# A change to a kernel

A Trainium2 kernel in raw Bass. Each change is traced through the code before it is run; then its result is given, and at the end why.

## The inputs

From the reference program:

~~~python
kernel_name = 'mk_decoder_preln_d1_seqx_r8_2d7449'
~~~

The reference program's inputs, by name, type and shape:

~~~text
x: float32 [2, 256, 512]
ctx_4096: float32 [2, 512, 512]
L0_attn_norm_w: float32 [512]
L0_attn_in_proj_w: float32 [18560, 512]
L0_attn_conv_w: float32 [10240, 4]
L0_attn_conv_b: float32 [10240]
L0_attn_dt_bias: float32 [128]
L0_attn_A_log: float32 [128]
L0_attn_Dp: float32 [128]
L0_attn_gnorm_w: float32 [8192]
L0_attn_out_proj_w: float32 [512, 8192]
L0_xattn_x1_scale: float32 [1]
L0_xattn_x1_zp: float32 [1]
L0_xattn_x2_scale: float32 [1]
L0_xattn_x2_zp: float32 [1]
L0_ffn_W_up: float32 [512, 512]
L0_ffn_gate_w: float32 [4, 512]
L0_ffn_expert_bias: float32 [4]
L0_ffn_lora_A: float32 [4, 8, 512]
L0_ffn_lora_B: float32 [4, 512, 8]
~~~

## The kernel

This version passes the check below. Parts that the changes do not touch are left out, as marked.

~~~python
from contextlib import ExitStack
import numpy as np
import concourse.bass as bass
from concourse import mybir
P = 128
D_MODEL = 512
KT = D_MODEL // P
TOK = 512
BLK = TOK // P
SEQS, SEQ = 2, 256
GROUPS = 8
PAIRS = 8
# ... lines 13 to 16 left out
WRING = 3
LEAD = 2
RING = 4
HALF = PAIRS // 2
TAPS = 4
PAD_TILES = 4
ROW = 32
# ... lines 24 to 38 left out
def decoder_program(nc, x, w_in, conv_tab, d_tab, gn_tab, nw_tab, dtb_tab, alog_tab, w_out, ctx_in,
# ... lines 40 to 43 left out
    with ExitStack() as stack:
        def sem(name):
            return stack.enter_context(nc.semaphore(name))
# ... lines 47 to 49 left out
        def put(name, shape, dt, at=None):
            size = int(np.prod(shape[1:])) * (2 if dt == BF16 else 4)
            where = top[0] if at is None else at[0]
            t = nc.alloc_sbuf_tensor_at(name, shape, dt, offset=where)
            place[name] = where
            if at is None:
                top[0] = where + (size + 31) // 32 * 32
            else:
                at[0] = where + (size + 31) // 32 * 32
            return t
        acc = put("acc", [P, BLK, D_MODEL], F32)
# ... lines 61 to 63 left out
        ones_f = put("ones_f", [P, 2], F32)
        half_f = put("half_f", [P, BLK], F32)
        ones_r = put("ones_r", [ROW + 2, P], F32R)
# ... lines 67 to 71 left out
        dt_all = put("dt_all", [P, BLK, P], F32)
        dtd_all = put("dtd_all", [P, SEQS, P], F32)
# ... lines 74 to 82 left out
        mv = put("mv", [P, BLK, 2], F32)
        var_e = put("var_e", [P, BLK], F32)
        rstd_t = put("rstd_t", [P, BLK], F32)
# ... lines 86 to 104 left out
        cacc = put("cacc", [P, 2, SEQS, SEQ], F32)
        th = put("th", [P, 2, TOK], F32)
        thg = put("thg", [P, TOK], F32)
        wo_raw = put("wo_raw", [P, 2, D_MODEL], F32)
        h_hi = put("h_hi", [P, KT, TOK], F32R)
        h_lo = put("h_lo", [P, KT, TOK], F32R)
        w_raw = put("w_raw", [P, WRING, D_MODEL], F32)
        w_hi = put("w_hi", [P, WRING, D_MODEL], F32R)
        w_lo = put("w_lo", [P, WRING, D_MODEL], F32R)
# ... lines 114 to 118 left out
        at = [place["y_hi"]]
        xt = put("xt", [P, BLK, D_MODEL], F32, at)
        hs = put("hs", [P, BLK, D_MODEL], F32, at)
        wdt_raw = put("wdt_raw", [P, D_MODEL], F32, at)
# ... lines 123 to 128 stand in the diff
        dt_h = put("dt_h", [P, TOK], F32, at)
        ac_h = put("ac_h", [P, TOK], F32, at)
        acs_h = put("acs_h", [P, TOK], F32, at)
        acs_hi = put("acs_hi", [P, TOK], F32R, at)
        acs_lo = put("acs_lo", [P, TOK], F32R, at)
        dtd_h = put("dtd_h", [P, SEQS, P], F32, at)
        one_row = put("one_row", [P, P], F32, at)
        nw = put("nw", [P, KT], F32, at)
        dtb = put("dtb", [P, 1], F32, at)
        alog = put("alog", [P, 1], F32, at)
        neg_a = put("neg_a", [P, 1], F32, at)
        ms_e = put("ms_e", [P, BLK], F32, at)
        rms = put("rms", [P, BLK], F32, at)
        both = put("both", [P, BLK], F32, at)
        assert at[0] <= top[0]
        at = [place["h_hi"]]
# ... lines 145 to 154 left out
        at = [place["hid"]]
# ... lines 156 to 158 left out
        at = [place["decay"]]
# ... lines 160 to 170 left out
        ps_p = [stack.enter_context(nc.psum_tensor(f"ps_p{i}", [P, TOK], F32)) for i in range(2)]
        ps_a = stack.enter_context(nc.psum_tensor("ps_a", [P, 2, TOK], F32))
        ps_t = stack.enter_context(nc.psum_tensor("ps_t", [P, TOK], F32))
        ps_y = stack.enter_context(nc.psum_tensor("ps_y", [P, TOK], F32))
        ps_o = stack.enter_context(nc.psum_tensor("ps_o", [P, TOK], F32))
        ps_x = stack.enter_context(nc.psum_tensor("ps_x", [P, TOK], F32))
        x_in = [sem(f"x_in{b}") for b in range(BLK)]
        tabs_in = sem("tabs_in")
# ... lines 179 to 186 left out
        pool_pre = sem("pool_pre")
        vec_pre = sem("vec_pre")
        act_pre = sem("act_pre")
        pe_pre = sem("pe_pre")
# ... lines 191 to 194 left out
        conved = sem("conved")
        conv_tanh = sem("conv_tanh")
        silu_made = sem("silu_made")
        gate_tanh = sem("gate_tanh")
        gate_made = sem("gate_made")
        conv_tab_set = sem("conv_tab_set")
# ... lines 201 to 260 left out
            return (g + (u + by) // PAIRS, (u + by) % PAIRS)
        def exists(last, u, by):
# ... lines 263 to 280 stand in the diff
            return 3 + 2 * u
        def conv_of(t):
            return t if t < 2 else 1 + t // 2
        def free_slot(g, u):
            return O_CREDIT + 2 * BLK * g - (BLK if u < HALF else 0)
        def turn_bank(k):
# ... lines 287 to 294 stand in the diff
                past(sp, w_lo_made, TILES * p + t - WRING + 1)
                sp.dma_start(w_raw[:, t % WRING, :],
                             w_in[bass.ds(TILES * p + t, 1)].rearrange("o p d -> p (o d)")
                             ).then_inc(w_in_s[t % WRING], 16)
# ... lines 299 to 309 left out
            for b in range(BLK):
                sp.dma_start(xt[:, b], x_blocks[:, b]).then_inc(x_in[b], 16)
            sp.dma_start(wdt_raw[:], w_in[TILES * GROUPS]).then_inc(wdt_in, 16)
            for dst, src in ((nw, nw_tab), (dtb, dtb_tab), (alog, alog_tab), (conv_all, conv_tab)):
                sp.dma_start(dst[:], src).then_inc(tabs_in, 16)
            for t in range(WRING):
                load_w(0, t)
# ... lines 317 to 345 stand in the diff
            def weights_ahead(g, u, i):
                p, v = following(g, u, LEAD)
                t = hid_tile(v) + i - (1 if u == 6 else 0)
                return p, t + 5
            run_steps(sp, step)
            sp.wait_ge(proj_made, TILES * GROUPS)
            sp.wait_ge(w_lo_made, TILES * GROUPS + 2)
            for s_w in range(WRING):
                sp.wait_ge(w_in_s[s_w], 16 * ((TILES * GROUPS + 4 - s_w) // WRING + 1))
# ... lines 355 to 358 left out
            sp.wait_ge(y_made, CREDIT + PAIRS * GROUPS)
            sp.dma_start(lb[:], lora_b).then_inc(ffn_in, 16)
            for b in range(BLK):
                sp.wait_ge(out_made, b + 1)
                sp.dma_start(out_blocks[:, b], acc[:, b, :]).then_inc(stored, 16)
            sp.wait_ge(stored, 16 * BLK)
        @block.gpsimd
        def _(pool):
            nc.gpsimd.memset(half_f[:], -0.5).then_inc(pool_pre, 1)
            for i, ap in enumerate((ident, ident_bf, mask_bf)):
                nc.gpsimd.memset(ap[:], 0.0).then_inc(pool_pre, 1)
            nc.gpsimd.memset(ones_f[:], 1.0).then_inc(pool_pre, 1)
            nc.gpsimd.memset(one_row[:], 1.0).then_inc(pool_pre, 1)
            pool.wait_ge(pool_pre, 6)
            for ap in (ident, ident_bf):
                nc.gpsimd.affine_select(out=ap[:], in_=ap[:], compare_op=ALU.not_equal, fill=1.0, base=0,
                                        pattern=[[-1, P]], channel_multiplier=1).then_inc(pool_pre, 1)
            nc.gpsimd.affine_select(out=mask_bf[:], in_=mask_bf[:], compare_op=ALU.is_ge, fill=MASKED,
                                    base=0, pattern=[[0, BLK], [1, P]],
                                    channel_multiplier=-1).then_inc(pool_pre, 1)
            pool.sem_inc(cdec_made, CREDIT)
            pool.sem_inc(y_lo_made, CREDIT)
            pool.wait_ge(vec_pre, V_VAR)
# ... lines 382 to 387 stand in the diff
                pool.wait_ge(e_made, PAIRS * g + u + 1)
                pool.wait_ge(y_made, CREDIT + PAIRS * g + u - 1)
                for h in range(2):
                    ins = nc.gpsimd.tensor_tensor(c_dec[:, u % 2, h], eacs[:, u % 2, h], c_cur[:], ALU.mult)
                ins.then_inc(cdec_made, 1)
            def low_part(g, u):
                pool.wait_ge(y_hi_made, PAIRS * g + u + 1)
                pool.wait_ge(o_made, free_slot(g, u))
                nc.gpsimd.tensor_tensor(y_lo[:, u, :], yg[:, u % 2, :], y_hi[:, u, :].bitcast(F32),
                                        ALU.subtract).then_inc(y_lo_made, 1)
# ... lines 398 to 401 left out
            c_decayed(0, 0)
            def step(g, u, last, first):
# ... lines 404 to 410 stand in the diff
            for i in range(2 * SEQS):
                s = slice(2 * (i % SEQS), 2 * (i % SEQS) + 2)
                pool.wait_ge(var_set, i + 1)
                nc.gpsimd.tensor_tensor(rstd_t[:, s], var_e[:, s], half_f[:, 0:2],
                                        ALU.pow).then_inc(rstd_set, 1)
        @block.scalar
# ... lines 417 to 424 stand in the diff
                act.wait_ge(w_in_s[t % WRING], 96 * p + 16 * (t // WRING + 1))
# ... lines 426 to 446 stand in the diff
                i = conv_of(t)
                act.wait_ge(conved, 3 * (CONVS * p + i) + 3)
                nc.scalar.activation(th[:, i % 2, :], cacc[:, i % 2].rearrange("c b t -> c (b t)"),
                                     ACT.Tanh).then_inc(conv_tanh, 1)
# ... lines 451 to 457 stand in the diff
                nc.scalar.activation(
                    eacs[:, u % 2], ps_a[:].rearrange("n h (b c i) -> n h b c i", b=SEQS, c=2)[:, :, :, 1, :],
                    ACT.Exp).then_inc(e_made, 1)
            def exp_decay(g, u):
# ... lines 462 to 465 left out
                for h in range(2):
                    for b in range(BLK):
                        ins = nc.scalar.activation(
                            decay[:, u % 2, h, b * P:(b + 1) * P], ps_a[:, h, b * P:(b + 1) * P], ACT.Exp,
                            bias=nacs_g[:, b, 2 * u + h:2 * u + h + 1])
                ins.then_inc(l_made, 1)
            def keep_state(g, u):
                act.wait_ge(state_made, CREDIT + PAIRS * g + u + 1)
                act.wait_ge(y_made, CREDIT + PAIRS * g + u - 1)
                nc.scalar.copy(prev[:, u % 2], ps_x[:, 0:2 * P].rearrange("n (b c) -> n b c", b=SEQS)
                               ).then_inc(prev_made, 1)
            def high_and_square(g, u):
                act.wait_ge(yg_made, PAIRS * g + u + 1)
                act.wait_ge(o_made, free_slot(g, u))
                nc.scalar.activation(y_hi[:, u, :], yg[:, u % 2, :], ACT.Copy).then_inc(y_hi_made, 1)
                act.wait_ge(ysum_made, CREDIT + PAIRS * g + u - 1)
                nc.scalar.activation(ysq[:, u % 2, :], yg[:, u % 2, :], ACT.Square).then_inc(ysq_made, 1)
            def hi_part_out(g, u):
# ... lines 484 to 487 left out
                nc.scalar.activation(wo_hi[:, u, :], wo_raw[:, u % 2, :], ACT.Copy,
                                     scale=gn_g[:, u:u + 1]).then_inc(wo_hi_made, 1)
# ... lines 490 to 496 left out
                nc.scalar.copy(c_cur[:], c_t[:].rearrange("n (b c i) -> n b c i", b=SEQS, c=2)[:, :, 1, :]
                               ).then_inc(c_copied, 1)
# ... lines 499 to 536 stand in the diff
                    exp_rows(*nxt)
                hi_part_out(g, u)
                if ahead:
                    hi_part(p, hid_tile(v) + 2 if u != 6 else 3)
                if u == 6 and not last:
                    tanh_conv(g + 1, 0)
                if near:
                    exp_decay(*nxt)
                if u == 7 and near:
                    keep_bc(nxt[0])
                high_and_square(g, u)
                if u == 6 and ahead:
                    tap(p, 1)
# ... lines 550 to 557 stand in the diff
                    hi_part(p, hid_tile(v) + 3)
# ... lines 559 to 565 stand in the diff
                if u == 5 and not last:
                    hi_part(g + 1, 2)
                    act.wait_ge(conv_tab_set, g + 2)
                    tap(g + 1, 0)
# ... lines 570 to 575 left out
            for s in range(SEQS):
                for k in range(KT):
                    act.wait_ge(n_turned, KT * s + k + 1)
                    nc.scalar.copy(n_tt[:, k, 2 * s * P:2 * (s + 1) * P],
                                   turn_bank(k)[:, 0:2 * P]).then_inc(n_kept, 1)
        @block.tensor
        def _(pe):
# ... lines 583 to 586 left out
            def three(bank, stat_hi, stat_lo, mov_hi, mov_lo, first, last):
                nc.tensor.matmul(bank, stat_hi, mov_hi, start=first, stop=False)
                nc.tensor.matmul(bank, stat_lo, mov_hi, start=False, stop=False)
# ... lines 590 to 601 stand in the diff
            for k in range(KT):
                pe.wait_ge(vec_pre, V_HLO + k)
                ins = three(ps_x[:], wdt_hi[:, k * P:(k + 1) * P], wdt_lo[:, k * P:(k + 1) * P],
                            h_hi[:, k, :], h_lo[:, k, :], k == 0, k == KT - 1)
# ... lines 606 to 612 stand in the diff
                elif t == 2:
                    past(pe, conved, 3 * (CONVS * p + 1))
                elif t == 3:
                    past(pe, conved, 3 * (CONVS * p + 2))
                elif t % 2 == 0:
                    pe.wait_ge(conved, 3 * (CONVS * p + conv_of(t)))
                else:
                    pe.wait_ge(gate_made, PAIRS * p + t // 2 - 1)
# ... lines 621 to 627 stand in the diff
                past(pe, hcd_made, PAIRS * g + u)
                if u == 0:
# ... lines 630 to 635 left out
            def spread(g, u):
                pe.wait_ge(rows_in[u % 2], 32 * HALF * g + 32 * (u // 2 + 1))
                past(pe, l_made, PAIRS * g + u)
                for h in range(2):
                    r = slice(ROW * h, ROW * h + 2)
                    ins = nc.tensor.matmul(ps_a[:, h, :], ones_r[r, :], rows[r, u % 2, :], start=True, stop=True)
                ins.then_inc(acs_spread, 1)
            def add_mask(g, u):
                pe.wait_ge(e_made, PAIRS * g + u + 1)
                for h in range(2):
                    ins = nc.tensor.matmul(ps_a[:, h, :], ident_bf[:],
                                           mask_bf[:].rearrange("j b i -> j (b i)"),
                                           start=False, stop=True, skip_group_check=True)
                ins.then_inc(acs_masked, 1)
            def states(g, u):
                pe.wait_ge(hcd_made, PAIRS * g + u + 1)
                if u == 0:
                    pe.wait_ge(cb_kept, g + 1)
                    pe.wait_ge(btok_made, g + 1)
                else:
                    pe.wait_ge(prev_made, CREDIT + PAIRS * g + u)
                if u == 1:
                    past(pe, ss_kept, g)
                for b in range(SEQS):
                    ins = nc.tensor.matmul(ps_x[:, b * P:(b + 1) * P], b_tok[:, b, :],
                                           hcd[:, u % 2, b, :], start=True, stop=True)
                ins.then_inc(state_made, 1)
# ... lines 663 to 702 left out
            def out_half(g, half, b):
                if b == 0:
                    pe.wait_ge(y_lo_made, CREDIT + PAIRS * g + HALF * (half + 1))
                    pe.wait_ge(wo_lo_made, CREDIT + PAIRS * g + HALF * (half + 1))
# ... lines 707 to 719 left out
            pe.wait_ge(vec_pre, V_ACS)
            for b in range(BLK):
                ins = nc.tensor.transpose(ps_y[:, b * P:(b + 1) * P], acs_h[:, b * P:(b + 1) * P], ident[:])
            ins.then_inc(pe_pre, 1)
# ... lines 724 to 745 stand in the diff
                    spread(*nxt)
# ... lines 747 to 753 stand in the diff
                elif near:
                    turn_hid(*nxt)
                if u == 6 and ahead:
                    project(p, 1)
                if ahead:
# ... lines 759 to 771 stand in the diff
                if u == 5 and not last:
                    project(g + 1, 0)
            run_steps(pe, step)
# ... lines 775 to 849 left out
        def _(dve):
            pre = [0]
            def mark(ins):
                ins.then_inc(vec_pre, 1)
                pre[0] += 1
                return pre[0]
# ... lines 856 to 861 left out
            for b in range(BLK):
                dve.wait_ge(vec_pre, b + 1)
                mark(nc.vector.bn_aggr(mv[:, b, :], stats[:, b, :]))
# ... lines 865 to 874 stand in the diff
            mark(nc.vector.tensor_tensor(both[:], both[:], mv[:, :, 1], ALU.mult))
            dve.wait_ge(vec_pre, pre[0])
# ... lines 877 to 890 stand in the diff
            def conv_table(p):
                past(dve, conved, 3 * CONVS * p)
                nc.vector.tensor_copy(conv_g[:], conv_all[:, bass.ds(p, 1)].rearrange(
                    "c o u k -> c (o u) k")).then_inc(conv_tab_set, 1)
                dve.wait_ge(conv_tab_set, p + 1)
            conv_table(0)
            def lo_part(p, t):
                dve.wait_ge(w_hi_made, TILES * p + t + 1)
# ... lines 899 to 956 stand in the diff
                    dst = cacc[:, i % 2, :, j:SEQ]
                    nc.vector.scalar_tensor_tensor(
                        out=dst, in0=src[:, :, 0:SEQ - j], scalar=conv_g[:, i, TAPS - 1 - j:TAPS - j],
                        in1=dst, op0=ALU.mult, op1=ALU.add).then_inc(conved, 1)
            def silu(p, t):
                i = conv_of(t)
                dve.wait_ge(conv_tanh, CONVS * p + i + 1)
                dst = hid[:, (i - 2) % RING, :] if i >= 2 else (b_t, c_t)[i][:]
                if i == 1:
                    past(dve, c_copied, p)
                nc.vector.scalar_tensor_tensor(
                    out=dst, in0=th[:, i % 2, :], scalar=1.0, in1=cacc[:, i % 2].rearrange("c b t -> c (b t)"),
                    op0=ALU.add, op1=ALU.mult).then_inc(silu_made, 1)
# ... lines 970 to 976 stand in the diff
                dve.wait_ge(y_made, CREDIT + PAIRS * g + u - 1)
                src = ps_t[:].rearrange("t (b h c) -> t b h c", b=BLK, h=2)
                heads = slice(2 * u, 2 * u + 2)
# ... lines 980 to 988 left out
            def mix(g, u):
# ... lines 990 to 993 left out
                nc.vector.tensor_tensor(m, m, cb[:].rearrange("j b i -> j (b i)").unsqueeze(1).to_broadcast(
                    [P, 2, TOK]), ALU.mult).then_inc(m_made, 1)
            def gated(g, u):
                dve.wait_ge(y_made, CREDIT + PAIRS * g + u + 1)
                nc.vector.scalar_tensor_tensor(out=y1[:], in0=hid[:, u % RING, :], scalar=d_g[:, u:u + 1],
                                               in1=ps_y[:], op0=ALU.mult, op1=ALU.add).then_inc(y1_made, 1)
# ... lines 1000 to 1004 left out
            def add_squares(g, u):
# ... lines 1006 to 1009 left out
                else:
                    dve.wait_ge(ysum_made, CREDIT + PAIRS * g + u)
                    ins = nc.vector.tensor_tensor(ysum[:], ysum[:], ysq[:, u % 2, :], ALU.add)
# ... lines 1013 to 1023 left out
            def add_out(g, b):
# ... lines 1025 to 1030 left out
                nc.vector.scalar_tensor_tensor(
                    out=acc[:, b, :], in0=o_part[:, b, :], scalar=rstd_g[:, b:b + 1],
                    in1=acc[:, b, :], op0=ALU.mult, op1=ALU.add).then_inc(o_added, 1)
            def keep_cb(g):
                dve.wait_ge(cb_made, g + 1)
                nc.vector.tensor_copy(cb[:].rearrange("j b i -> j (b i)"), ps_x[:]).then_inc(cb_kept, 1)
            def head_tables(g):
                h = bass.ds(HEADS * g, HEADS)
                nc.vector.tensor_copy(nacs_g[:], nacs_all[:, :, h])
                nc.vector.tensor_copy(dt_g[:], dt_all[:, :, h])
                nc.vector.tensor_copy(dtd_g[:], dtd_all[:, :, h]).then_inc(head_tabs, 1)
                dve.wait_ge(head_tabs, g + 1)
            def out_tables(g):
                past(dve, y1_made, PAIRS * g)
                dve.wait_ge(wo_lo_made, CREDIT + PAIRS * g)
                nc.vector.tensor_copy(d_g[:], d_all[:, bass.ds(g, 1)].rearrange("c o u -> c (o u)"))
# ... lines 1047 to 1094 stand in the diff
                    silu_gate(*nxt)
                if u == 6 and not last:
                    lo_part(g + 1, 2)
                    conv(g + 1, 0)
                if u == 0:
                    out_tables(g)
                lo_part_out(g, u)
# ... lines 1102 to 1108 stand in the diff
                elif near:
                    tokens_hid(*nxt)
                if u == 6 and not last:
# ... lines 1112 to 1118 left out
                    lo_part(p, 4)
                if ahead:
                    conv(p, hid_tile(v))
# ... lines 1122 to 1128 stand in the diff
                if last and u >= 6:
                    context_levels(u - 6)
            done = [0]
# ... lines 1132 to 1147 left out
            def scales():
                dve.wait_ge(proj_made, TILES * GROUPS)
                dve.wait_ge(w_lo_made, TILES * GROUPS + 2)
                dve.wait_ge(w_in_s[(TILES * GROUPS + 4) % WRING], 16 * ((TILES * GROUPS + 4) // WRING + 1))
# ... lines 1152 to 1259 left out
            for s in range(SEQS):
                dve.wait_ge(zm_turned, s + 1)
                nc.vector.tensor_copy(zm_t[:, 2 * s:2 * s + 2].rearrange("z b t -> z (b t)"),
                                      ps_p[1][0:LORA, 2 * s * P:2 * (s + 1) * P]).then_inc(zmt_kept, 1)
                for b in (2 * s, 2 * s + 1):
                    dve.wait_ge(f_made, b + 1)
# ... lines 1266 to 1282 stand in the diff
    from concourse.bass_utils import run_bass_kernel_spmd as run
    a = {k: np.asarray(v) for k, v in inputs.items()}
    d_inner = GROUPS * PAIRS * P
# ... lines 1286 to 1296 left out
    conv = np.concatenate([a["L0_attn_conv_w"], a["L0_attn_conv_b"][:, None]], axis=1)
# ... lines 1298 to 1329 left out
~~~

## The check

Each version is built for the chip and then run in the instruction-level simulator with its race detector on. The run must end, and the outputs must be finite and agree with the reference within bounds. A version can fail by a data race, a semaphore race, a deadlock, NaN or inf, wrong values, a read of memory that it has not written, or a refusal by the build. The simulator fills memory that was never written with NaN and refuses most reads of bytes that still belong to an earlier tile.

## Change 1, to the kernel above

~~~diff
--- before.py
+++ after.py
@@ -123,6 +123,7 @@
         wdt_hi = put("wdt_hi", [P, D_MODEL], F32R, at)
         wdt_lo = put("wdt_lo", [P, D_MODEL], F32R, at)
         dtx = put("dtx", [P, TOK], F32, at)
+        dt_abs = put("dt_abs", [P, TOK], F32, at)
         ex = put("ex", [P, TOK], F32, at)
         zz = put("zz", [P, 2, TOK], F32, at)
         poly = put("poly", [P, TOK], F32, at)
@@ -263,18 +264,14 @@
             return not last or u + by < PAIRS
         def run_steps(eng, step):
             for u in range(HALF):
-                step(0, u, False, u)
+                step(0, u, False, True)
             with eng.Fori(0, GROUPS - 1) as g:
                 for u in range(HALF, PAIRS):
-                    step(g, u, False, None)
+                    step(g, u, False, False)
                 for u in range(HALF):
-                    step(g + 1, u, False, None)
+                    step(g + 1, u, False, False)
             for u in range(HALF, PAIRS):
-                step(GROUPS - 1, u, True, None)
-        def projects(u, last, first):
-            return exists(last, u, LEAD) and (first is None or u + LEAD >= RING)
-        def finishes(u, last, first):
-            return exists(last, u, LEAD - 1) and (first is None or u - 1 + LEAD >= RING)
+                step(GROUPS - 1, u, True, False)
         def hid_tile(u):
             return 2 + 2 * u
         def gate_tile(u):
@@ -287,8 +284,13 @@
             return ps_t if k % 2 == 0 else ps_y
         def turn_bank_bf(k):
             return turn_bank(k)[:, 0:TOK // 2].bitcast(BF16)
+        def bank_of(p, t):
+            if isinstance(p, int) and p == 0 and t in (2, 3):
+                return (ps_o, ps_x)[t - 2]
+            return ps_p[t % 2]
         last_group = GROUPS - 1
         block = stack.enter_context(nc.Block())
+        h_banks = [ps_t, ps_y, ps_o, ps_a[:, 0, :]]
         @block.sync
         def _(sp):
             def load_w(p, t):
@@ -317,29 +319,27 @@
             for dst, src in ((d_all, d_tab), (gn_all, gn_tab)):
                 sp.dma_start(dst[:], src).then_inc(tabs_in, 16)
             sp.dma_start(cst[:], consts.to_broadcast([P, 8])).then_inc(tabs_in, 16)
-            load_w(0, 3)
-            load_w(0, 4)
+            for t in range(WRING, 2 + 2 * LEAD + WRING):
+                load_w(0, t)
             sp.wait_ge(vec_pre, V_ACS_SPLIT)
             for i, part in enumerate((acs_hi, acs_lo)):
                 sp.dma_start(acs_rows[i].rearrange("q h t -> (q h) t"), part[:].bitcast(F32)
                              ).then_inc(rows_out, 16)
-            load_w(0, 5)
-            load_w(0, 6)
             sp.wait_ge(rows_out, 32)
             load_rows(0, 0)
             load_rows(0, 1)
-            for t in range(2, 2 + 2 * RING):
-                load_w(0, t + 5)
             load_wo(0, 0)
             load_wo(0, 1)
+            for t in range(2 + 2 * LEAD + WRING, 2 + 2 * LEAD + 5):
+                load_w(0, t)
             def step(g, u, last, first):
                 if exists(last, u, 2):
                     load_rows(*following(g, u, 2))
-                if projects(u, last, first):
+                if exists(last, u, LEAD):
                     load_w(*weights_ahead(g, u, 0))
                 if exists(last, u, 2):
                     load_wo(*following(g, u, 2))
-                if projects(u, last, first):
+                if exists(last, u, LEAD):
                     load_w(*weights_ahead(g, u, 1))
                     if u == 5 and not last or u == 6:
                         load_w(*weights_ahead(g, u, 2))
@@ -382,6 +382,10 @@
             nc.gpsimd.tensor_tensor(rstd_t[:], var_e[:], half_f[:], ALU.pow).then_inc(pool_pre, 1)
             pool.wait_ge(vec_pre, V_MS)
             nc.gpsimd.tensor_tensor(rms[:], ms_e[:], half_f[:], ALU.pow).then_inc(pool_pre, 1)
+            for b in range(BLK):
+                pool.wait_ge(act_pre, A_HS + b)
+                nc.gpsimd.tensor_tensor(acc[:, b, :], acc[:, b, :], xt[:, b, :], ALU.add
+                                        ).then_inc(pool_pre, 1)
             def c_decayed(g, u):
                 if u == 0:
                     pool.wait_ge(c_copied, g + 1)
@@ -404,7 +408,7 @@
                 if exists(last, u, 1):
                     c_decayed(*following(g, u, 1))
                 low_part(g, u)
-                if u == 0 and first is None:
+                if u == 0 and not first:
                     norm(g - 1)
             run_steps(pool, step)
             norm(last_group)
@@ -417,8 +421,6 @@
         def _(act):
             act.sem_inc(ysq_made, CREDIT)
             act.sem_inc(prev_made, CREDIT)
-            act.wait_ge(tabs_in, 16 * 7)
-            nc.scalar.activation(neg_a[:], alog[:], ACT.Exp).then_inc(act_pre, 1)
             act.wait_ge(wdt_in, 16)
             nc.scalar.activation(wdt_hi[:], wdt_raw[:], ACT.Copy).then_inc(act_pre, 1)
             def hi_part(p, t):
@@ -426,21 +428,29 @@
                 past(act, proj_made, TILES * p + t - WRING + 1)
                 nc.scalar.activation(w_hi[:, t % WRING, :], w_raw[:, t % WRING, :],
                                      ACT.Copy).then_inc(w_hi_made, 1)
+            act.wait_ge(pool_pre, G_CONST + 2)
+            for b in range(BLK):
+                act.wait_ge(vec_pre, V_ACC + b)
+                nc.scalar.activation(hs[:, b, :], acc[:, b, :], ACT.Copy, scale=rms[:, b:b + 1]
+                                     ).then_inc(act_pre, 1)
             hi_part(0, 0)
-            hi_part(0, 1)
+            act.wait_ge(tabs_in, 16 * 7)
             for k in range(KT):
                 act.wait_ge(pe_pre, k + 1)
-                nc.scalar.activation(h_hi[:, k, :], turn_bank(k)[:], ACT.Copy,
+                nc.scalar.activation(h_hi[:, k, :], h_banks[k][:], ACT.Copy,
                                      scale=nw[:, k:k + 1]).then_inc(act_pre, 1)
-            act.wait_ge(vec_pre, V_DTX)
-            nc.scalar.activation(ex[:], dtx[:], ACT.Abs).then_inc(act_pre, 1)
-            act.wait_ge(act_pre, 7)
-            nc.scalar.activation(ex[:], ex[:], ACT.Exp, scale=-1.0).then_inc(act_pre, 1)
+            hi_part(0, 1)
+            hi_part(0, 2)
+            nc.scalar.activation(neg_a[:], alog[:], ACT.Exp).then_inc(act_pre, 1)
+            act.wait_ge(pe_pre, PE_DT)
+            nc.scalar.activation(dt_abs[:], ps_x[:], ACT.Abs, bias=dtb[:, 0:1]).then_inc(act_pre, 1)
+            act.wait_ge(act_pre, A_ABS)
+            nc.scalar.activation(ex[:], dt_abs[:], ACT.Exp, scale=-1.0).then_inc(act_pre, 1)
             def tap(p, t):
                 i = conv_of(t)
                 act.wait_ge(proj_made, TILES * p + t + 1)
                 past(act, silu_made, CONVS * p + i - 1)
-                nc.scalar.activation(cacc[:, i % 2].rearrange("c b t -> c (b t)"), ps_p[t % 2][:],
+                nc.scalar.activation(cacc[:, i % 2].rearrange("c b t -> c (b t)"), bank_of(p, t)[:],
                                      ACT.Identity, bias=conv_g[:, i, TAPS:TAPS + 1],
                                      scale=conv_g[:, i, TAPS - 1:TAPS]).then_inc(tapped, 1)
             def tanh_conv(p, t):
@@ -451,7 +461,7 @@
             def tanh_gate(p, u):
                 act.wait_ge(proj_made, TILES * p + gate_tile(u) + 1)
                 past(act, gate_made, PAIRS * p + u)
-                nc.scalar.activation(thg[:], ps_p[1][:], ACT.Tanh, scale=0.5).then_inc(gate_tanh, 1)
+                nc.scalar.activation(thg[:], bank_of(p, gate_tile(u))[:], ACT.Tanh, scale=0.5).then_inc(gate_tanh, 1)
             def exp_rows(g, u):
                 act.wait_ge(acs_spread, PAIRS * g + u + 1)
                 act.wait_ge(cdec_made, CREDIT + PAIRS * g + u - 1)
@@ -499,38 +509,36 @@
             def keep_half(g, b):
                 act.wait_ge(o_made, O_CREDIT + 2 * BLK * g + b + 1)
                 nc.scalar.copy(o_part[:, b, :], ps_o[:]).then_inc(o_kept, 1)
+            act.wait_ge(conv_tab_set, 1)
             for t in (0, 1):
-                act.wait_ge(conv_tab_set, 1)
-                hi_part(0, t + 2)
+                hi_part(0, t + WRING)
                 tap(0, t)
-                tanh_conv(0, t)
+            hi_part(0, 5)
+            tanh_gate(0, 0)
             act.wait_ge(vec_pre, V_ACS)
             for b in range(SEQS):
                 nc.scalar.activation(dtd_h[:, b, :], acs_h[:, 2 * b * P:(2 * b + 1) * P], ACT.Exp,
                                      scale=-1.0, bias=acs_h[:, (2 * b + 1) * P - 1:(2 * b + 1) * P]
                                      ).then_inc(act_pre, 1)
-            hi_part(0, 4)
-            tap(0, 2)
-            hi_part(0, 5)
-            tanh_conv(0, 2)
-            tanh_gate(0, 0)
             act.wait_ge(pe_pre, PE_ACS_T)
             nc.scalar.activation(nacs_all[:].rearrange("t b h -> t (b h)"), ps_y[:], ACT.Copy,
                                  scale=-1.0).then_inc(act_pre, 1)
+            tanh_conv(0, 0)
+            tanh_conv(0, 1)
+            tap(0, 2)
+            exp_rows(0, 0)
+            hi_part(0, 6)
+            tanh_conv(0, 2)
             keep_bc(0)
-            exp_rows(0, 0)
+            tap(0, 4)
             exp_decay(0, 0)
-            for u in range(1, RING):
-                hi_part(0, hid_tile(u) + 2)
-                tap(0, hid_tile(u))
-                hi_part(0, hid_tile(u) + 3)
-                if u == 1:
-                    keep_state(0, 0)
-                tanh_conv(0, hid_tile(u))
-                tanh_gate(0, u)
+            hi_part(0, 7)
+            tanh_conv(0, 4)
+            keep_state(0, 0)
+            tanh_gate(0, 1)
             def step(g, u, last, first):
                 near = exists(last, u, 1)
-                ahead = projects(u, last, first)
+                ahead = exists(last, u, LEAD)
                 p, v = following(g, u, LEAD)
                 nxt = following(g, u, 1)
                 if near:
@@ -550,8 +558,6 @@
                     hi_part(p, 4)
                 if ahead:
                     tap(p, hid_tile(v))
-                if near and u != 7:
-                    keep_state(*nxt)
                 if u == 6 and ahead:
                     tanh_conv(p, 1)
                 if ahead:
@@ -559,7 +565,7 @@
                     tanh_conv(p, hid_tile(v))
                 if u >= HALF:
                     keep_half(g, u - HALF)
-                if near and u == 7:
+                if near:
                     keep_state(*nxt)
                 if ahead:
                     tanh_gate(p, v)
@@ -590,12 +596,10 @@
                 return nc.tensor.matmul(bank, stat_hi, mov_lo, start=False, stop=last)
             pe.wait_ge(pool_pre, G_CONST)
             for k in range(KT):
-                if k >= 2:
-                    pe.wait_ge(vec_pre, V_HLO + k - 2)
                 for b in range(BLK):
                     if k == 0:
-                        pe.wait_ge(vec_pre, V_HS + b)
-                    ins = nc.tensor.transpose(turn_bank(k)[:, b * P:(b + 1) * P],
+                        pe.wait_ge(act_pre, A_HS + b)
+                    ins = nc.tensor.transpose(h_banks[k][:, b * P:(b + 1) * P],
                                               hs[:, b, k * P:(k + 1) * P], ident[:])
                 ins.then_inc(pe_pre, 1)
             pe.wait_ge(vec_pre, V_WDT)
@@ -606,7 +610,13 @@
             ins.then_inc(pe_pre, 1)
             def project(p, t):
                 pe.wait_ge(w_lo_made, TILES * p + t + 1)
-                if t == 0:
+                if isinstance(p, int) and p == 0 and t < 6:
+                    if t == 3:
+                        pe.wait_ge(vec_pre, V_DTX)
+                        pe.wait_ge(act_pre, A_ABS)
+                    elif t > 3:
+                        pe.wait_ge(conved, 3 * (t - 3))
+                elif t == 0:
                     past(pe, conved, 3 * CONVS * p)
                 elif t == 1:
                     past(pe, gate_made, PAIRS * p)
@@ -621,7 +631,7 @@
                 s = t % WRING
                 for k in range(KT):
                     w = slice(k * P, (k + 1) * P)
-                    ins = three(ps_p[t % 2][:], w_hi[:, s, w], w_lo[:, s, w], h_hi[:, k, :], h_lo[:, k, :],
+                    ins = three(bank_of(p, t)[:], w_hi[:, s, w], w_lo[:, s, w], h_hi[:, k, :], h_lo[:, k, :],
                                 k == 0, k == KT - 1)
                 ins.then_inc(proj_made, 1)
             def turn_hid(g, u):
@@ -724,22 +734,23 @@
             for b in range(BLK):
                 ins = nc.tensor.transpose(ps_t[:, b * P:(b + 1) * P], dt_h[:, b * P:(b + 1) * P], ident[:])
             ins.then_inc(pe_pre, 1)
+            project(0, 4)
+            spread(0, 0)
             pe.wait_ge(vec_pre, V_DTD)
+            pe.wait_ge(gate_made, 1)
             for b in range(SEQS):
                 ins = nc.tensor.transpose(ps_x[:, b * P:(b + 1) * P], dtd_h[:, b, :], ident[:])
             ins.then_inc(pe_pre, 1)
             pe.wait_ge(vec_pre, V_TOK)
+            pe.wait_ge(act_pre, A_NACS)
             group_products(0)
+            add_mask(0, 0)
             turn_hid(0, 0)
-            spread(0, 0)
-            project(0, 4)
-            add_mask(0, 0)
+            project(0, 5)
             states(0, 0)
-            for t in range(5, 2 + 2 * RING):
-                project(0, t)
             def step(g, u, last, first):
                 near = exists(last, u, 1)
-                ahead = projects(u, last, first)
+                ahead = exists(last, u, LEAD)
                 p, v = following(g, u, LEAD)
                 nxt = following(g, u, 1)
                 if near:
@@ -747,7 +758,7 @@
                 scan(g, u)
                 if near:
                     add_mask(*nxt)
-                if u == 0 and first is None:
+                if u == 0 and not first:
                     sum_squares(g - 1)
                 if u == 7 and near:
                     group_products(nxt[0])
@@ -759,13 +770,11 @@
                     project(p, hid_tile(v))
                 if u == 7 and near:
                     turn_hid(*nxt)
-                elif near:
-                    states(*nxt)
                 if u >= HALF:
                     out_half(g, 0, u - HALF)
-                elif first is None:
+                elif not first:
                     out_half(g - 1, 1, u)
-                if u == 7 and near:
+                if near:
                     states(*nxt)
                 if ahead:
                     project(p, gate_tile(v))
@@ -865,10 +874,6 @@
             dve.wait_ge(vec_pre, pre[0])
             n = mark(nc.vector.tensor_scalar_add(var_e[:], mv[:, :, 1], EPS))
             assert n == V_VAR
-            dve.wait_ge(act_pre, 2)
-            n = mark(nc.vector.tensor_tensor(wdt_lo[:], wdt_raw[:], wdt_hi[:].bitcast(F32), ALU.subtract))
-            assert n == V_WDT
-            mark(nc.vector.tensor_scalar_mul(neg_a[:], neg_a[:], -1.0))
             dve.wait_ge(pool_pre, G_CONST + 1)
             mark(nc.vector.tensor_tensor(both[:], rstd_t[:], rstd_t[:], ALU.mult))
             dve.wait_ge(vec_pre, pre[0])
@@ -877,14 +882,13 @@
             n = mark(nc.vector.tensor_scalar_add(ms_e[:], both[:], EPS))
             assert n == V_MS
             for b in range(BLK):
-                mark(nc.vector.tensor_scalar(acc[:, b, :], xt[:, b, :], mv[:, b, 0:1], rstd_t[:, b:b + 1],
-                                             ALU.subtract, ALU.mult))
-            dve.wait_ge(pool_pre, G_CONST + 2)
-            for b in range(BLK):
-                dve.wait_ge(vec_pre, V_MS + 1 + b)
-                n = mark(nc.vector.tensor_scalar(hs[:, b, :], acc[:, b, :], rms[:, b:b + 1], None, ALU.mult))
-                assert n == V_HS + b
-            n = mark(nc.vector.tensor_copy(ones_r[:], one_row[0:ROW + 2, :]))
+                n = mark(nc.vector.tensor_scalar(acc[:, b, :], xt[:, b, :], mv[:, b, 0:1],
+                                                 rstd_t[:, b:b + 1], ALU.subtract, ALU.mult))
+                assert n == V_ACC + b
+            dve.wait_ge(act_pre, A_WDT)
+            n = mark(nc.vector.tensor_tensor(wdt_lo[:], wdt_raw[:], wdt_hi[:].bitcast(F32), ALU.subtract))
+            assert n == V_WDT
+            mark(nc.vector.tensor_copy(ones_r[:], one_row[0:ROW + 2, :]))
             dve.wait_ge(tabs_in, 16 * 7)
             mark(nc.vector.tensor_scalar_mul(conv_all[:], conv_all[:], 0.5))
             dve.wait_ge(vec_pre, pre[0])
@@ -899,58 +903,21 @@
                 s = t % WRING
                 nc.vector.tensor_tensor(w_lo[:, s, :], w_raw[:, s, :], w_hi[:, s, :].bitcast(F32),
                                         ALU.subtract).then_inc(w_lo_made, 1)
-            lo_part(0, 0)
-            lo_part(0, 1)
             for k in range(KT):
-                dve.wait_ge(act_pre, 3 + k)
+                dve.wait_ge(act_pre, A_HHI + k)
                 n = mark(nc.vector.scalar_tensor_tensor(
-                    out=h_lo[:, k, :], in0=turn_bank(k)[:], scalar=nw[:, k:k + 1],
+                    out=h_lo[:, k, :], in0=h_banks[k][:], scalar=nw[:, k:k + 1],
                     in1=h_hi[:, k, :].bitcast(F32), op0=ALU.mult, op1=ALU.subtract))
                 assert n == V_HLO + k
-            dve.wait_ge(pe_pre, 5)
-            n = mark(nc.vector.tensor_scalar(dtx[:], ps_x[:], dtb[:, 0:1], None, ALU.add))
-            assert n == V_DTX
-            for b in range(SEQS):
-                mark(nc.vector.tensor_tensor(acc[:, b, :], acc[:, b, :], xt[:, b, :], ALU.add))
-            dve.wait_ge(act_pre, 8)
-            mark(nc.vector.tensor_scalar_add(poly[:], ex[:], 2.0))
-            dve.wait_ge(vec_pre, pre[0])
-            mark(nc.vector.reciprocal(zz[:, 1, :], poly[:]))
-            dve.wait_ge(vec_pre, pre[0])
-            mark(nc.vector.tensor_tensor(zz[:, 0, :], ex[:], zz[:, 1, :], ALU.mult))
-            dve.wait_ge(vec_pre, pre[0])
-            mark(nc.vector.tensor_tensor(zz[:, 1, :], zz[:, 0, :], zz[:, 0, :], ALU.mult))
-            dve.wait_ge(vec_pre, pre[0])
-            mark(nc.vector.tensor_scalar_mul(poly[:], zz[:, 1, :], 1.0 / 15))
-            for c in (13, 11, 9, 7, 5, 3):
-                dve.wait_ge(vec_pre, pre[0])
-                mark(nc.vector.scalar_tensor_tensor(out=poly[:], in0=poly[:], scalar=1.0 / c,
-                                                    in1=zz[:, 1, :], op0=ALU.add, op1=ALU.mult))
-            mark(nc.vector.tensor_scalar_max(dtx[:], dtx[:], 0.0))
-            dve.wait_ge(vec_pre, pre[0])
-            mark(nc.vector.scalar_tensor_tensor(out=poly[:], in0=poly[:], scalar=1.0, in1=zz[:, 0, :],
-                                                op0=ALU.add, op1=ALU.mult))
-            dve.wait_ge(vec_pre, pre[0])
-            mark(nc.vector.scalar_tensor_tensor(out=dt_h[:], in0=poly[:], scalar=2.0, in1=dtx[:],
-                                                op0=ALU.mult, op1=ALU.add))
-            dve.wait_ge(vec_pre, pre[0])
-            mark(nc.vector.tensor_scalar(ac_h[:], dt_h[:], neg_a[:, 0:1], None, ALU.mult))
-            dve.wait_ge(vec_pre, pre[0])
-            for b in range(BLK):
-                t = slice(b * P, (b + 1) * P)
-                n = mark(nc.vector.tensor_tensor_scan(acs_h[:, t], one_row[:], ac_h[:, t], 0.0,
-                                                      ALU.mult, ALU.add))
-            assert n == V_ACS, n
-            dve.wait_ge(vec_pre, pre[0])
-            mark(nc.vector.tensor_copy(acs_hi[:], acs_h[:]))
-            dve.wait_ge(vec_pre, pre[0])
-            n = mark(nc.vector.tensor_tensor(acs_lo[:], acs_h[:], acs_hi[:].bitcast(F32), ALU.subtract))
-            assert n == V_ACS_SPLIT, n
+            for t in range(WRING):
+                lo_part(0, t)
+            dve.wait_ge(act_pre, A_NEG)
+            mark(nc.vector.tensor_scalar_mul(neg_a[:], neg_a[:], -1.0))
             def conv(p, t):
                 i = conv_of(t)
                 c = CONVS * p + i
                 dve.wait_ge(tapped, c + 1)
-                src = ps_p[t % 2][:].rearrange("c (b t) -> c b t", b=SEQS)
+                src = bank_of(p, t)[:].rearrange("c (b t) -> c b t", b=SEQS)
                 for j in range(1, TAPS):
                     if j > 1:
                         dve.wait_ge(conved, 3 * c + j - 1)
@@ -970,7 +937,7 @@
             def silu_gate(p, u):
                 dve.wait_ge(gate_tanh, PAIRS * p + u + 1)
                 nc.vector.scalar_tensor_tensor(out=gate[:, u % RING, :], in0=thg[:], scalar=1.0,
-                                               in1=ps_p[1][:], op0=ALU.add,
+                                               in1=bank_of(p, gate_tile(u))[:], op0=ALU.add,
                                                op1=ALU.mult).then_inc(gate_made, 1)
             def tokens_hid(g, u):
                 dve.wait_ge(hid_turned, PAIRS * g + u + 1)
@@ -1047,48 +1014,80 @@
                 nc.vector.tensor_copy(gn_g[:], gn_all[:, bass.ds(g, 1)].rearrange("c o u -> c (o u)")
                                       ).then_inc(out_tab_set, 1)
                 dve.wait_ge(out_tab_set, g + 1)
-            for t in (0, 1):
-                lo_part(0, t + 2)
-                conv(0, t)
-                silu(0, t)
+            dve.wait_ge(pe_pre, PE_DT)
+            n = mark(nc.vector.tensor_scalar(dtx[:], ps_x[:], dtb[:, 0:1], 0.0, ALU.add, ALU.max))
+            assert n == V_DTX
+            dve.wait_ge(act_pre, A_EX)
+            mark(nc.vector.tensor_scalar_add(poly[:], ex[:], 2.0))
+            dve.wait_ge(vec_pre, pre[0])
+            mark(nc.vector.reciprocal(zz[:, 1, :], poly[:]))
+            lo_part(0, 3)
+            dve.wait_ge(vec_pre, pre[0])
+            mark(nc.vector.tensor_tensor(zz[:, 0, :], ex[:], zz[:, 1, :], ALU.mult))
+            dve.wait_ge(vec_pre, pre[0])
+            mark(nc.vector.tensor_tensor(zz[:, 1, :], zz[:, 0, :], zz[:, 0, :], ALU.mult))
+            dve.wait_ge(vec_pre, pre[0])
+            mark(nc.vector.tensor_scalar_mul(poly[:], zz[:, 1, :], 1.0 / 13))
             lo_part(0, 4)
-            dve.wait_ge(act_pre, 10)
+            for c in (11, 9, 7, 5, 3):
+                dve.wait_ge(vec_pre, pre[0])
+                mark(nc.vector.scalar_tensor_tensor(out=poly[:], in0=poly[:], scalar=1.0 / c,
+                                                    in1=zz[:, 1, :], op0=ALU.add, op1=ALU.mult))
+            lo_part(0, 5)
+            dve.wait_ge(vec_pre, pre[0])
+            mark(nc.vector.scalar_tensor_tensor(out=poly[:], in0=poly[:], scalar=1.0, in1=zz[:, 0, :],
+                                                op0=ALU.add, op1=ALU.mult))
+            silu_gate(0, 0)
+            dve.wait_ge(vec_pre, pre[0])
+            mark(nc.vector.scalar_tensor_tensor(out=dt_h[:], in0=poly[:], scalar=2.0, in1=dtx[:],
+                                                op0=ALU.mult, op1=ALU.add))
+            dve.wait_ge(vec_pre, pre[0])
+            mark(nc.vector.tensor_scalar(ac_h[:], dt_h[:], neg_a[:, 0:1], None, ALU.mult))
+            dve.wait_ge(vec_pre, pre[0])
+            for b in range(BLK):
+                t = slice(b * P, (b + 1) * P)
+                n = mark(nc.vector.tensor_tensor_scan(acs_h[:, t], one_row[:], ac_h[:, t], 0.0,
+                                                      ALU.mult, ALU.add))
+            assert n == V_ACS, n
+            dve.wait_ge(vec_pre, pre[0])
+            mark(nc.vector.tensor_copy(acs_hi[:], acs_h[:]))
+            dve.wait_ge(vec_pre, pre[0])
+            n = mark(nc.vector.tensor_tensor(acs_lo[:], acs_h[:], acs_hi[:].bitcast(F32), ALU.subtract))
+            assert n == V_ACS_SPLIT, n
+            conv(0, 0)
+            conv(0, 1)
+            silu(0, 0)
+            dve.wait_ge(pe_pre, PE_DT_T)
+            mark(nc.vector.tensor_copy(dt_all[:].rearrange("t b h -> t (b h)"), ps_t[:]))
+            silu(0, 1)
+            dve.wait_ge(act_pre, A_DTD)
             n = mark(nc.vector.tensor_tensor(
                 dtd_h[:], dtd_h[:], dt_h[:].rearrange("h (b c t) -> h b c t", b=SEQS, c=2)[:, :, 0, :],
                 ALU.mult))
             assert n == V_DTD, n
             conv(0, 2)
-            lo_part(0, 5)
+            dve.wait_ge(pe_pre, PE_DTD_T)
+            n = mark(nc.vector.tensor_copy(dtd_all[:].rearrange("t b h -> t (b h)"), ps_x[:, 0:2 * P]))
+            assert n == V_TOK, n
+            dve.wait_ge(act_pre, A_NACS)
+            dve.wait_ge(vec_pre, V_TOK)
+            head_tables(0)
             silu(0, 2)
-            dve.wait_ge(pe_pre, 7)
-            mark(nc.vector.tensor_copy(dt_all[:].rearrange("t b h -> t (b h)"), ps_t[:]))
-            dve.wait_ge(pe_pre, 8)
-            mark(nc.vector.tensor_copy(dtd_all[:].rearrange("t b h -> t (b h)"), ps_x[:, 0:2 * P]))
-            dve.wait_ge(act_pre, 11)
-            dve.wait_ge(vec_pre, pre[0])
-            n = mark(nc.vector.tensor_copy(ones_f[:, 1:2], ones_f[:, 0:1]))
-            assert n == V_TOK, n
-            head_tables(0)
-            silu_gate(0, 0)
             keep_cb(0)
+            lo_part(0, 6)
             tokens_hid(0, 0)
             mix(0, 0)
-            for b in range(SEQS, BLK):
-                mark(nc.vector.tensor_tensor(acc[:, b, :], acc[:, b, :], xt[:, b, :], ALU.add))
-            for u in range(1, RING):
-                lo_part(0, hid_tile(u) + 2)
-                conv(0, hid_tile(u))
-                lo_part(0, hid_tile(u) + 3)
-                silu(0, hid_tile(u))
-                silu_gate(0, u)
+            conv(0, 4)
+            lo_part(0, 7)
+            dve.wait_ge(pool_pre, G_RES)
             def step(g, u, last, first):
                 near = exists(last, u, 1)
-                ahead = projects(u, last, first)
+                ahead = exists(last, u, LEAD)
                 p, v = following(g, u, LEAD)
                 nxt = following(g, u, 1)
                 if u == 7 and near:
                     head_tables(nxt[0])
-                if finishes(u, last, first):
+                if exists(last, u, LEAD - 1):
                     if u == 7:
                         silu(nxt[0], 1)
                     silu(nxt[0], hid_tile(nxt[1]))
@@ -1102,7 +1101,7 @@
                 if ahead:
                     lo_part(p, hid_tile(v) + 2 if u != 6 else 3)
                 gated(g, u)
-                if u == 0 and first is None:
+                if u == 0 and not first:
                     keep_squares(g - 1)
                 if u == 7 and near:
                     keep_cb(nxt[0])
@@ -1122,7 +1121,7 @@
                 add_squares(g, u)
                 if ahead:
                     lo_part(p, hid_tile(v) + 3)
-                if u < HALF and first is None:
+                if u < HALF and not first:
                     add_out(g - 1, u)
                 if u == 5 and not last:
                     conv_table(g + 1)
@@ -1266,17 +1265,29 @@
                     nc.vector.tensor_tensor(acc[:, b, :], acc[:, b, :], f_banks[b][:], ALU.add
                                             ).then_inc(out_made, 1)
 G_CONST = 9
+G_RES = G_CONST + 2 + BLK
+A_WDT = 1
+A_HS = A_WDT + 1
+A_HHI = A_HS + BLK
+A_NEG = A_HHI + KT
+A_ABS = A_NEG + 1
+A_EX = A_ABS + 1
+A_DTD = A_EX + SEQS
+A_NACS = A_DTD + 1
 V_VAR = 2 * BLK + 1
-V_WDT = V_VAR + 1
-V_MS = V_WDT + 4
-V_HS = V_MS + BLK + 1
-V_HLO = V_HS + BLK + 2
-V_DTX = V_HLO + KT
-V_ACS = V_DTX + 2 + 5 + 6 + 4 + BLK
+V_MS = V_VAR + 3
+V_ACC = V_MS + 1
+V_WDT = V_ACC + BLK
+V_HLO = V_WDT + 3
+V_DTX = V_HLO + KT + 1
+V_ACS = V_DTX + 5 + 5 + 3 + BLK
 V_ACS_SPLIT = V_ACS + 2
-V_DTD = V_ACS_SPLIT + 1
-V_TOK = V_DTD + 3
-PE_ACS_T = 6
+V_DTD = V_ACS_SPLIT + 2
+V_TOK = V_DTD + 1
+PE_DT = KT + 1
+PE_ACS_T = PE_DT + 1
+PE_DT_T = PE_ACS_T + 1
+PE_DTD_T = PE_DT_T + 1
 C_COL = 9 + 2 * SEQS + SEQS
 def kernel(**inputs):
     import concourse.bacc as bacc
~~~

### Trace

1. Hunks in order.
- `dt_abs` joins the `y_hi` overlay, and later overlay buffers move by 2048 bytes.
- `run_steps` passes `True/False` for `first`. `projects` and `finishes` go, replaced by `exists`.
- `bank_of` sends tiles 2 and 3 of group 0 to `ps_o` and `ps_x`. `h_banks` gives four transpose banks.
- SP reorders the weight loads.
- Pool takes over `acc += xt`.
- ACT takes over `hs`, delays `neg_a`, makes `dt_abs` from `ps_x`, and shortens its preamble.
- ACT's `keep_state` and PE's `states` move later within a step.
- PE has new prologue waits and order.
- DVE drops one polynomial term and interleaves the preamble.
- The constants are renumbered.

2. Space. Overlay in bytes: `xt` 8192, `hs` 8192, three wdt 6144, `dtx` 2048, `dt_abs` 2048, `ex` 2048, `zz` 4096, `poly`, `dt_h`, `ac_h`, `acs_h`, `acs_hi`, `acs_lo` 12288, `dtd_h` 1024, `one_row` 512, seven small 224: 46816. The declarations beneath (lines 114 to 118) are left out. `y_hi` indexed `[:, u, :]` for eight u takes 16384, and `y_lo` and `wo_hi` have the same indexing. Three such buffers hold 49152, but their order is unseen.

3. Does the shifted overlay clash with its later owners? `y_hi[:,0]` covers `xt`, which Pool now reads. ACT writes it after `yg_made`, which DVE reaches only after `dve.wait_ge(pool_pre, G_RES)`. That line orders Pool's reads before the write, and Pool's `acc` writes before `add_out`.

4. ACT counts: `wdt_hi` 1, `hs` 2..5, `h_hi` 6..9, `neg_a` 10, `dt_abs` 11, `ex` 12, `dtd_h` 13 and 14, `nacs_all` 15. The constants give A_HS 2, A_HHI 6, A_NEG 10, A_ABS 11, A_EX 12, A_DTD 14, A_NACS 15. All agree.

5. Pool counts: six memsets, three selects, `rstd_t` 10, `rms` 11, four adds up to 15. G_RES is 9+2+4 = 15. Each add waits `A_HS + b`, so ACT has finished reading `acc[:, b]`. Both operands are fp32 SBUF, legal for Pool.

6. DVE counts: V_VAR 9, `both` twice, V_MS 12, V_ACC 13..16, V_WDT 17, `ones_r` 18, `conv_all` 19, V_HLO 20..23, `neg_a` 24, V_DTX 25. Five marks reach 30, five loop marks 35, the product 36, `dt_h` 37, `ac_h` 38, the scans 42 = V_ACS. The split ends at 44, `dt_all` is 45, V_DTD 46, V_TOK 47. All the asserts hold. PE: transposes 1..4, PE_DT 5, then 6, 7, 8.

7. Values. The polynomial now starts at 1/13. With z at most 1/3 the dropped term is 2z^15/15, about 1e-8, which is harmless. `dtx` becomes max(x+dtb, 0), while `dt_abs` supplies |x+dtb|. `ones_f` column 1 was already set by the memset of the whole tile. `neg_a` is negated after A_NEG and used after a wait on mark 37.

8. Banks in the prologue. Does `project` overwrite a bank still being read? The dt matmul waits `V_HLO + k` up to 23, so every `h_banks` reader is done before tile 0.
- Tile 2 to `ps_o`: safe by that wait.
- Tile 3 to `ps_x`: waits V_DTX and A_ABS, both readers.
- Tile 4 to `ps_p[0]`: conved 3, meaning conv 0 done.
- Tile 5 to `ps_p[1]`: conved 6.
- Tile 6, in step 0: conved 3*4 = 12, after conv(0,4).
- Tile 7: gate_made 2.
- The dtd transposes into `ps_x` wait `gate_made` 1, after `silu_gate(0, 0)`.
- `group_products` waits V_TOK and A_NACS, freeing `ps_x`, `ps_t` and `ps_y`.

9. Do two engines read one bank unordered? ACT's `dt_abs` and DVE's `dtx` both read `ps_x` after `PE_DT` with nothing between them. The Trainium skill's PSUM page says two engines on one bank and quadrant collide on silicon, reads against reads included. On the chip that is a real hazard. For the stated check, both accesses are reads and neither can change the other's value. Whether its detector flags read-read is not shown by any printed line. This stays open as the main risk.

10. Weight ring. SP loads 3..8, each waiting `w_lo_made` t-2. Tile 8 needs 6, and DVE's `lo_part(0, 5)` precedes V_ACS_SPLIT, so SP gets there. Tiles 9 and 10 need 7 and 8, made by `lo_part(0, 6)` and `(0, 7)`. The rows that `spread(0, 0)` needs are issued before tile 9. The first step loads hid_tile(2)+5 = 11, so there is no gap.

11. Prologue deadlock. ACT `hi_part(0, 3)` needs proj_made 1, which needs lo 1, issued earlier on DVE. `hi_part(0, 5)` needs proj_made 3; tile 2 has no further bank wait. `tanh_gate(0, 0)` needs tile 3: lo 4 comes after DVE's reciprocal, itself after A_EX, earlier on ACT. `silu_gate(0, 0)` then passes. DVE reaches V_ACS; ACT makes `dtd_h`, and `nacs_all` follows PE count 6.

12. Continuing: `tanh_conv(0, 0)` needs conved 3 and `tap(0, 2)` needs silu_made 1, both issued on DVE before it waits for A_DTD and later tapped 3. PE passes tile 4, `spread`, dtd and V_TOK. `exp_rows` precedes `keep_bc` on ACT, so `add_mask` gets e_made 1. `exp_decay` follows, then `mix`, then conv(0,4), which gives `tanh_conv(0, 4)` its conved 12. `states` uses `hcd_made` from `tokens_hid`, ahead of `mix`. No cycle in the printed lines.

13. Middle step. PE: project hid, `out_half`, `states`, project gate. ACT: `tap`, `tanh_conv`, `keep_half`, `keep_state`, `tanh_gate`. The consumers follow the producers' order. `scan` of the next step needs `prev_made`, already issued. At u=0, `past(pe, ss_kept, g)` in `states(g,1)` follows `sum_squares`, and DVE's `keep_squares` precedes its next-step work. Last half: `near` is false at u=7 and `ahead` at u=6, so no missing tile is awaited.

14. `bank_of` inside the loop: p is a register, or an integer 0 only with t at least 6, so it falls back to `ps_p`. `tap`, `conv`, `tanh_gate`, `silu_gate` and `project` all use it consistently.

15. Weighing. Counts, ring, banks and order all close. The riskiest new access is tile 3 into `ps_x`, closed by `pe.wait_ge(vec_pre, V_DTX)` with `pe.wait_ge(act_pre, A_ABS)`. The unordered pair of reads of `ps_x` is the one possible failure, as a bank conflict. The overlay's assert is a lesser one. The forecast is a pass, with B as the alternative.

Verdict before the run: it passes the check (chance of passing: 66 in 100).

### Result

The version failed with a data race.

~~~text
PsumBankConflict: PSUM bank conflict (core 0): Activation READ(ps_x) and the earlier DVE READ(ps_x) both use PSUM bank 7, partitions 0-31, and nothing orders them: the earlier instruction is DVE instruction #29 and engine Activation is only synchronized with DVE instructions through #24.
Prior Instruction I-3427 : DVE TensorScalarPtr wait:S[pe_pre]>=5 out=[dt.float32@dtx_112_set:[[512, 128], [1, 512]]] in=[dt.float32@ps_x_set:[[512, 128], [1, 512]], dt.float32@dtb_125_set:[[1, 128], [1, 1]], 0] op0=AluOpType.add reverse0=False op1=AluOpType.max reverse1=False apply_transpose=False is_tensor_scalar_addr=False is_scalar_tensor_tensor=False is_tensor_tensor_scan=False negate_second_output=False  update:S[vec_pre]++1
Current Instruction I-826 : ACT Activation wait:S[pe_pre]>=5 out=[dt.float32@dt_abs_113_set:[[512, 128], [1, 512]]] in=[dt.float32@ps_x_set:[[512, 128], [1, 512]], dt.float32@dtb_125_set:[[1, 128], [1, 1]], 1, 0] func=ActivationFunctionType.Abs  update:S[act_pre]++1
~~~

## Trying a fix

Step 9 found this pair. DVE instruction #29 makes `dtx` and ACT makes `dt_abs` from `ps_x`, bank 7, both behind only `pe_pre>=5`; ACT is synchronized with DVE only through #24. DVE must await A_ABS before `dtx`, since its next operation awaits A_EX anyway.

~~~diff
--- before.py
+++ after.py
@@ -1016,4 +1016,5 @@
                 dve.wait_ge(out_tab_set, g + 1)
             dve.wait_ge(pe_pre, PE_DT)
+            dve.wait_ge(act_pre, A_ABS)
             n = mark(nc.vector.tensor_scalar(dtx[:], ps_x[:], dtb[:, 0:1], 0.0, ALU.add, ALU.max))
             assert n == V_DTX
~~~

Count 11 of `act_pre` is `dt_abs` itself, so DVE's read of `ps_x` now follows ACT's. ACT needs nothing from DVE's `dtx` to reach that count, so the wait adds no cycle, and no count moves. The other new shared banks have waits between their readers. What remains is a second fault in the reordered prologue or steps, hidden until now, partly behind left-out lines. A pass is more likely than not. Chance of passing: 77 in 100.

The patched version passed the check.

The pass confirms that the unordered pair was the only thing the check objected to; it was not run on a chip. The patch cures the fault and gives up only the overlap of the two reads, with PE's own A_ABS wait before tile 3 now implied by V_DTX. "DVE must await A_ABS" is too strong: an ACT wait for `V_DTX` before `dt_abs` would also order them.

## Why change 1 failed

The Trainium skill's PSUM page gives the deciding rule: two engines on one bank and quadrant at once collide, a ScalarE read with a VectorE read included. It measured error 1004 and wrong data, so a chip run is at risk whenever the reads overlap. Before the change only DVE read `ps_x` here, and ACT took its Abs from `dtx` in SBUF after waiting for `V_DTX`. This kernel on a chip: not run.

The trace in hindsight. Step 9 had the exact pair and cited the page that makes read against read a collision. It then set the finding aside because "neither can change the other's value". That reason is false on the chip, where the same page reports colliding readers getting wrong data. The unknown it named, whether the detector flags two reads, was weighed toward a pass; the first result shows that it does, and that the check counts the bank conflict as a data race.

Step 15 repeats the error by ranking tile 3's write, whose two waits do close it, above the unordered reads.

The recounted numbers hold: 46816 bytes in step 2, the semaphore counts in steps 4 to 6, the waits of 12 and 2 in step 8, the ring in step 10. Two details are wrong without changing a conclusion. In step 3, `y_hi[:,0]` covers only `xt[:, 0]`, and the `G_RES` wait serves the other blocks too. In step 14, "t at least 6" is too strong: step 0's `silu_gate(*nxt)` passes integer 0 with `gate_tile(1)`, which is 5, and the last half passes integer 7. The fallback to `ps_p` holds because `bank_of` diverts only tiles 2 and 3 of group 0.

To carry over. When a change makes two engines access the same quadrant of one PSUM bank, here ScalarE and VectorE reads, check that waits order the two accesses against each other, directly or through other instructions. A shared wait on the matmul that filled the bank does not order them, and two unordered reads are already a bank conflict.
